# A change to a kernel

A Trainium2 kernel in raw Bass. Each change is traced through the code before it is run; then its result is given, and at the end why.

## The inputs

From the reference program:

~~~python
kernel_name = 'mk_adaln_d1_jaxref_r4_3edea1'
~~~

The reference program's inputs, by name, type and shape:

~~~text
L0_attn_x: float32 [8, 1024, 256]
L0_attn_Wq: float32 [256, 256]
L0_attn_bq: float32 [256]
L0_attn_Wk: float32 [256, 256]
L0_attn_bk: float32 [256]
L0_attn_Wv: float32 [256, 256]
L0_attn_bv: float32 [256]
L0_attn_Wp: float32 [256, 256]
L0_attn_bp: float32 [256]
L0_ffn_wqkv: float32 [2, 256, 1536]
L0_ffn_q_scale: float32 [2, 64]
L0_ffn_k_scale: float32 [2, 64]
L0_ffn_wo: float32 [2, 512, 256]
L0_ffn_ln_g: float32 [2, 256]
L0_ffn_ln_b: float32 [2, 256]
L0_ffn_w1: float32 [2, 256, 1364]
L0_ffn_b1: float32 [2, 1364]
L0_ffn_w2: float32 [2, 682, 256]
L0_ffn_b2: float32 [2, 256]
L0_c: float32 [8, 256]
L0_wmod: float32 [256, 1536]
~~~

## The kernel

This version passes the check below. Parts that the changes do not touch are left out, as marked.

~~~python
from contextlib import ExitStack
import numpy as np
import concourse.bass as bass
from concourse import mybir
F32 = mybir.dt.float32
F32R = mybir.dt.float32r
BF16 = mybir.dt.bfloat16
I32 = mybir.dt.int32
ALU = mybir.AluOpType
ACT = mybir.ActivationFunctionType
AX = mybir.AxisListType
P = 128
B, T, C = 8, 1024, 256
TB = T // P
CK = C // P
# ... lines 16 to 19 left out
G1 = H1 // 4
# ... lines 21 to 77 left out
class Signal:
    def __init__(self, sems, nc, name, per, by=1):
        self.sem, self.per, self.by, self.seen = sems.enter_context(nc.semaphore(name)), per, by, 0
        sems.signals.append(self)
    def at(self, i, n):
        return i * (self.per * self.by) + ((self.per + n) * self.by + 1)
    def before(self, i, n):
        return self.at(i, n - self.per)
class Chain(Signal):
    def start(self, eng, i):
        self.eng, self.i, self.seen = eng, i, 0
    def step(self, ins):
# ... lines 90 to 94 left out
def seed_rsqrt(eng, chain, y, v):
    bits_y, bits_v = y.bitcast(I32), v.bitcast(I32)
    chain.step(eng.tensor_scalar(bits_y, bits_v, 1, None, ALU.logical_shift_right))
    chain.step(eng.tensor_scalar(bits_y, bits_y, -1, 0x5f3759df, ALU.mult, ALU.add))
def newton_rsqrt(eng, chain, y, v, tmp):
    chain.step(eng.tensor_tensor(tmp, y, y, ALU.mult))
    chain.step(eng.scalar_tensor_tensor(out=tmp, in0=tmp, scalar=-0.5, in1=v, op0=ALU.mult, op1=ALU.mult))
    return eng.scalar_tensor_tensor(out=y, in0=tmp, scalar=1.5, in1=y, op0=ALU.add, op1=ALU.mult)
def modulation_stage(nc, sems, c_in, wmod, mod_dram):
    with ExitStack() as ctx:
        sb = lambda name, shape, dt=F32: ctx.enter_context(nc.sbuf_tensor(name, shape, dt))
# ... lines 106 to 126 left out
        stored = sems.enter_context(nc.semaphore("m_stored"))
        steps = Chain(sems, nc, "m_steps", 9)
        prime(nc, sems.signals)
        block = ctx.enter_context(nc.Block())
        @block.sync
        def _(sp):
# ... lines 133 to 135 left out
            sp.dma_start(mod_dram, mod[:, :, :]).then_inc(stored, 16)
            sp.wait_ge(stored, 16)
        @block.gpsimd
# ... lines 139 to 143 left out
        @block.scalar
# ... lines 145 to 147 left out
        @block.tensor
# ... lines 149 to 161 left out
        @block.vector
        def _(dve):
            steps.start(dve, 0)
            dve.wait_ge(exp_done, 1)
            steps.step(dve.tensor_scalar(grown[:, :], grown[:, :], 1.0, None, ALU.add))
            steps.step(dve.reciprocal(grown[:, :], grown[:, :]))
# ... lines 168 to 172 left out
            steps.step(dve.tensor_copy(mod[:, :, :], raw))
            scales, gates = mod[:, 1:5:3, :], mod[:, 2:6:3, :]
            steps.step(dve.tensor_scalar(scales, scales, 1.0, None, ALU.add))
            steps.step(dve.scalar_tensor_tensor(out=size[:, :, :], in0=gates, scalar=-1.0, in1=gates,
                                                op0=ALU.mult, op1=ALU.max))
            steps.step(dve.tensor_scalar(size[:, :, :], size[:, :, :], 0.25, None, ALU.max))
            steps.step(dve.tensor_scalar(sign[:, :, :], gates, 0.0, 2.0, ALU.is_ge, ALU.mult))
            steps.step(dve.tensor_scalar(sign[:, :, :], sign[:, :, :], 1.0, None, ALU.subtract))
            steps.step(dve.tensor_tensor(gates, size[:, :, :], sign[:, :, :], ALU.mult))
# ... lines 182 to 186 left out
NSTEP = len(STEPS1)
LAST = G1 - 1
DIAGONALS = [n for n, (half, s) in enumerate(STEPS1) if s >= 4 * half]
NDIAGONAL = len(DIAGONALS)
SCALE_PIECES = 16
SCALED = 12
# ... lines 193 to 199 stand in the diff
    before = sum(k for other, k in plan.items() if place(other) < place(at))
    return range(before, before + plan.get(at, 0))
UNIT_AT = ((5, 1), (3, 0), (2, 0), (0, 0), (5, 0), (4, 0), (1, 0), (4, 1), (7, 1), (7, 0), (6, 1), (6, 0))
UNITS = [(t, piece, pair) for t, piece in UNIT_AT for pair in range(2)]
assert sorted(UNIT_AT) == [(t, piece) for t in range(TB) for piece in range(t // 4 + 1)]
NUNIT = len(UNITS)
PER_STEP = NUNIT // NSTEP
UNIT_LEAD = 4
def units_at(g, n):
    k = PER_STEP * (n + UNIT_LEAD)
    group, k = (g + 1, k) if k < NUNIT else (g + 2, k - NUNIT)
    return [(group % G1, k + j, group // G1) for j in range(PER_STEP)]
# ... lines 212 to 223 stand in the diff
    units = [(("u", group, k), ahead + later) for group, k, later in units_at(g, n) if mode != "closing" or later == 0]
    fills = [(("s", g, n, 0), ahead)] + units[:1] + [(("s", g, n, 1), ahead)] + units[1:]
    if mode == "body":
        fills += [(what, ahead if g == 0 else 1) for what in PREP_AT.get((g, n), [])]
        fills += [(what, 0) for what in AFTER_AT.get((g, n), [])]
    return fills
def fill_orders():
    in_order = lambda table: [what for at in sorted(table, key=lambda at: ((at[0] - 1) % G1, at[1])) for what in table[at]]
    later_groups = [(g, n) for g in range(1, G1) for n in range(NSTEP)]
    body = [x for g, n in later_groups for x in step_fills(g, n, 0, "body")]
    body += [x for n in range(NSTEP) for x in step_fills(0, n, 1, "body")]
    lead = [(what, 0) for what in in_order(PREP_AT)] + [(("u", 0, k), 0) for k in range(NUNIT)]
    lead += [(("u", 1, k), 0) for k in range(PER_STEP * UNIT_LEAD)]
    lead += [x for n in range(NSTEP) for x in step_fills(0, n, 0, "lead")]
    closing = [x for g, n in later_groups for x in step_fills(g, n, 0, "closing")]
# ... lines 239 to 244 stand in the diff
    groups_first = lambda what: (what[1], what[2:]) if what[0] in "su" else (0, ())
    seen, counts = {}, {}
# ... lines 247 to 252 left out
def fills_before():
    before = {}
    for mode, order in ORDERS.items():
        last = {} if mode == "lead" else {SLOT_OF[what]: (what, at - 1) for what, at in ORDERS["body"]}
        for what, at in order:
            before[mode, what] = last.get(SLOT_OF[what])
            last[SLOT_OF[what]] = (what, at)
    return before
FILL_BEFORE = fills_before()
def attention_stage(nc, sems, x_in, w_in, b_in, mod_dram, x1_dram, f_dram, parts_unused, max_unused, turns):
    with ExitStack() as ctx:
        sb = lambda name, shape, dt=F32: ctx.enter_context(nc.sbuf_tensor(name, shape, dt))
        ps = lambda name, shape, dt=F32: ctx.enter_context(nc.psum_tensor(name, shape, dt))
        sig = lambda name, per, by=1: Signal(sems, nc, name, per, by)
        plain = lambda name: sems.enter_context(nc.semaphore(name))
        NW = 4
        NT = len(TERMS_Q)
        parts_dram = [nc.dram_tensor(f"a_parts_{n}", (2, C, T), F32, kind="Internal").ap() for n in "qk"]
# ... lines 271 to 287 left out
        for name in ("x", "f"):
            norms[name] = dict(stats=sb(f"a_{name}_stats", [P, TB, 6]), aggr=sb(f"a_{name}_aggr", [P, TB, 2]),
                               rstd=sb(f"a_{name}_rstd", [P, TB]), var=sb(f"a_{name}_var", [P, TB]),
# ... lines 291 to 301 stand in the diff
        nm = sb("a_nm", [P, 2, 2, TB])
        m_part = sb("a_m_part", [4 * TB, 2, P], F32R)
# ... lines 304 to 315 left out
        x_loaded = sig("a_x_loaded", 1, 16)
        mod_in_loaded = sig("a_mod_in_loaded", 1, 16)
        x_var = sig("a_x_var", 1)
        x_seeded = sig("a_x_seeded", 1)
        x_rstd = sig("a_x_rstd", 1)
        x_scaled = sig("a_x_scaled", SCALED)
        h_ready = sig("a_h_ready", 1)
        full = {key: sig(f"a_{key[0]}_full{key[1]}", n) for key, n in FILLS_OF.items()}
        read = {key: sig(f"a_{key[0]}_read{key[1]}", n) for key, n in FILLS_OF.items()}
# ... lines 325 to 331 stand in the diff
        max_turned = sig("a_max_turned", G1)
        max_hi = sig("a_max_hi", G1)
        max_taken = sig("a_max_taken", G1)
        NMAX = 4
        max_loaded = [sig(f"a_max_loaded{g}", NMAX, 16) for g in range(G1)]
        mod_loaded = sig("a_mod_loaded", 1, 16)
        xr_loaded = sig("a_xr_loaded", 1, 16)
        cleared = sig("a_cleared", 2 * G1 * NDIAGONAL)
        values_met = sig("a_values_met", G1 * NSTEP)
        out_read = sig("a_out_read", 2 * G1)
        out_turned = sig("a_out_turned", 2 * G1)
        out_taken = sig("a_out_taken", 2 * G1)
        yT_hi = sig("a_yT_hi", CK)
        gated = sig("a_gated", 4)
        biased = sig("a_biased", 1)
        x1_done = sig("a_x1_done", 2)
        f_var = sig("a_f_var", 1)
        f_seeded = sig("a_f_seeded", 1)
        f_rstd = sig("a_f_rstd", 1)
        f_scaled = sig("a_f_scaled", SCALED)
        f_done = sig("a_f_done", 1)
        x1_stored = sig("a_x1_stored", 1, 16)
        f_stored = sig("a_f_stored", 1, 16)
# ... lines 355 to 358 left out
        dve_steps = Chain(sems, nc, "a_dve_steps", 2 * NORM_STEPS + 2 * G1)
# ... lines 360 to 363 left out
        block = ctx.enter_context(nc.Block())
# ... lines 365 to 367 left out
        def run(eng, program):
            program("lead", 0)
# ... lines 370 to 372 left out
        def groups(mode, i):
            if mode == "lead":
                return [(0, 0)]
            later_groups = [(g, i) for g in range(1, G1)]
# ... lines 377 to 382 stand in the diff
        def _(sp):
            sp.dma_start(xl[:, :, :], rows_of(x_in, 0)).then_inc(x_loaded.sem, 16)
# ... lines 385 to 392 left out
            def load_x(a, at):
                _, turned, _, k = slot_of(("xT", CK - 1))
                sp.wait_ge(turned.sem, turned.at(a - 1, k + 1))
                sp.dma_start(xl[:, :, :], rows_of(x_in, at)).then_inc(x_loaded.sem, 16)
# ... lines 397 to 408 stand in the diff
                        rows = parts_dram[w][part, 4 * g * D1:(4 * g + 4) * D1, :]\
                            .rearrange("(p r d) t -> r d p t", r=2, d=D1)
                        for r in range(2):
                            to = st[64 * r + j * D1:64 * r + (j + 1) * D1, 2 * g:2 * g + 2, :]
                            sp.dma_start(to.bitcast(F32), rows[r]).then_inc(stacks_loaded[g].sem, 16)
            def scores_are_met(g, i):
                sp.wait_ge(values_met.sem, values_met.at(i, g * NSTEP))
# ... lines 416 to 433 left out
            def begin_next(a):
                load_x(a + 2, (a + 2) % turns)
# ... lines 436 to 446 stand in the diff
                pass_maxima(0, a + 1)
                scores_are_met(4, a)
# ... lines 449 to 457 left out
            store_parts(0, 0)
            store_parts(1, 0)
# ... lines 460 to 462 left out
            store_parts(2, 0)
            store_parts(3, 0)
            for g in range(1, G1):
# ... lines 466 to 482 left out
        @block.gpsimd
        def _(pool):
# ... lines 485 to 497 left out
            for r in range(2):
                rows = slice(64 * r, 64 * r + 64)
# ... lines 500 to 508 left out
            def modulate(dst, src, name, shift, scale, scaled, done, k, a):
                aggr, rstd = norms[name]["aggr"], norms[name]["rstd"]
                ts = slice(2 * (k % 4), 2 * (k % 4) + 2)
# ... lines 512 to 515 left out
                elif k < SCALED:
# ... lines 517 to 519 left out
                else:
                    pool.wait_ge(scaled.sem, scaled.at(a, SCALED))
                    ins = pool.tensor_tensor(dst[:, ts, :], dst[:, ts, :], shift.broadcast_to([P, 2, C]), ALU.add)
# ... lines 523 to 528 left out
            def modulate_f(k, a):
                modulate(f_t, x1, "f", modb[:, 1:2, :], modb[:, 2:3, :], f_scaled, f_done, k, a)
            def clear_future(g, n, a):
# ... lines 532 to 538 stand in the diff
                if q == 0:
                    pool_steps.start(pool, i)
                    pool.wait_ge(mod_loaded.sem, mod_loaded.at(i, 1))
                    pool.wait_ge(xr_loaded.sem, xr_loaded.at(i, 1))
                    pool_steps.step(pool.tensor_tensor(gate_bp[:, 0, :], modb[:, 0, :], b_p[:, :], ALU.mult))
                    pool_steps.end()
                ts = slice(2 * q, 2 * q + 2)
                ins = pool.tensor_tensor(x1[:, ts, :], x1[:, ts, :], gate_bp[:, :, :].broadcast_to([P, 2, C]), ALU.add)
                if q == 3:
                    ins.then_inc(biased.sem, 1)
            def add_rows(q, i):
                pool.wait_ge(biased.sem, biased.at(i, 1))
                pool.wait_ge(gated.sem, gated.at(i, 2 * (q // 2) + 2))
                ts = slice(2 * q, 2 * q + 2)
                ins = pool.tensor_tensor(x1[:, ts, :], x1[:, ts, :], f_t[:, ts, :], ALU.add)
                if q % 2:
                    ins.then_inc(x1_done.sem, 1)
            def program(mode, i):
                if mode == "lead":
                    for k in range(SCALE_PIECES):
                        modulate_x(k, 1)
                for g, a in groups(mode, i):
                    for n in range(NSTEP):
# ... lines 562 to 566 left out
                        if mode != "lead":
                            for q in BIAS_AT.get((g, n), ()):
                                add_bias(q, i)
                        if mode == "body":
                            for k in pieces_at(X_AT, (g, n)):
                                modulate_x(k, i + 2)
                            for q in ROWS_AT.get((g, n), ()):
                                add_rows(q, i)
                if mode == "closing":
# ... lines 576 to 582 left out
                    pool.tensor_tensor(rows, rows, modb[:, 1:2, :].broadcast_to(shape), ALU.add).then_inc(end_done, 1)
            pool.sem_inc(x_scaled.sem, SCALED)
            run(pool, program)
        def inverse_root(act, chain, name, a):
            n = norms[name]
            act.wait_ge(var_of[name].sem, var_of[name].at(a, 1))
            chain.step(act.activation(n["log"][:, :], n["var"][:, :], ACT.Ln))
            act.activation(n["rstd"][:, :], n["log"][:, :], ACT.Exp, scale=-0.5).then_inc(seeded_of[name].sem, 1)
        @block.scalar
        def _(act):
# ... lines 593 to 598 left out
            def program(mode, i):
                chain = act_lead_steps if mode == "lead" else act_steps
                chain.start(act, 0 if mode == "lead" else i)
# ... lines 602 to 604 left out
                    act.activation(h_hi[:, what[1], :], slot[:, :], ACT.Copy).then_inc(done.sem, 1)
                def qk_high(what, a):
                    _, m, half = what
# ... lines 608 to 619 stand in the diff
                    step = g * NSTEP + n
# ... lines 621 to 629 stand in the diff
                    act.wait_ge(values_met.sem, values_met.at(a, g * NSTEP + (NSTEP if half else 4)))
                    act.wait_ge(out_turned.sem, out_turned.at(a, 2 * g + half))
                    act.activation(o_un[:, :], outp[:, :], ACT.Copy).then_inc(out_read.sem, 1)
                def maxima_high(g, a):
                    act.wait_ge(max_turned.sem, max_turned.at(a, g + 1))
                    for other in range(G1):
# ... lines 636 to 638 left out
                if mode == "lead":
# ... lines 640 to 642 left out
                    for m in MATRICES:
                        for half in range(2):
                            qk_high(("qk", m, half), 0)
# ... lines 646 to 660 stand in the diff
                                    high(what, xT_hi, i + 1)
                                elif what[0] == "qk":
                                    qk_high(what, i + 1)
                            for what in AFTER_AT.get((g, n), []):
                                if what[0] == "yT":
# ... lines 666 to 672 left out
                if mode == "closing":
                    copy_output(LAST, 1, i)
                    for c in range(CK):
                        high(("yT", c), yT_hi, i)
                    inverse_root(act, chain, "f", i)
            run(act, program)
        @block.tensor
        def _(pe):
            pe.wait_ge(const_made, 13)
            pe.wait_ge(lo_split, 1)
            def program(mode, i):
                def fill(what, a):
                    slot, filled, _, _ = slot_of(what)
                    before = FILL_BEFORE[mode, what]
                    if before is not None:
                        other, at = before
# ... lines 689 to 699 left out
                def three(out, lhs, rhs, first, last):
                    for j, (a, b) in enumerate(((0, 0), (0, 1), (1, 0))):
                        mm = pe.matmul(out, lhs[a], rhs[b], start=(first and j == 0), stop=(last and j == 2))
                    return mm
                def project_tokens(what, w, a):
                    slot, filled = fill(what, a)
                    for t in range(2):
                        tok = slice((2 * what[1] + t) * P, (2 * what[1] + t + 1) * P)
# ... lines 708 to 711 left out
                def project_qk(what, a):
# ... lines 713 to 717 left out
                    w, col = m // CK, slice((m % CK) * P, (m % CK + 1) * P)
                    tok = slice(512 * half, 512 * half + 512)
# ... lines 720 to 723 left out
                def prepare(what, a):
# ... lines 725 to 728 left out
                    elif what[0] == "qk":
# ... lines 730 to 732 left out
                def finish(what, a):
                    if what[0] == "yT":
                        if what[1] == 0:
                            pe.wait_ge(out_taken.sem, out_taken.at(a, 2 * G1))
                        turn_chunk(what, y, a)
                    else:
                        if what[1] == 0:
                            for c in range(CK):
                                read_of(("yT", c), a)
                        project_tokens(what, 3, a)
                def add_mask(slot, at, mask, spans):
                    for part, (lo, hi) in enumerate(spans):
                        for r in range(2):
                            rows = slice(64 * r, 64 * r + 64)
                            mm = pe.matmul(slot[:, 512 * r + at + lo:512 * r + at + hi], ident_h[rows, part, :],
                                           mask[rows, part, lo:hi], start=False, stop=(part == 1))
                    return mm
                def first_pass(g, k, a):
                    t, piece, pair = UNITS[k]
                    if k == 0:
                        pe.wait_ge(stacks_loaded[g].sem, stacks_loaded[g].at(a, 4 * NT))
                    slot, filled = fill(("u", g, k), a)
                    cols = min(512, (t + 1) * P - 512 * piece)
                    diagonal = piece == t // 4
                    for r in range(2):
                        rows = slice(64 * r, 64 * r + UROWS)
                        mm = pe.matmul(slot[:, 512 * r:512 * r + cols], q_st[rows, 2 * g + pair, t * P:(t + 1) * P],
                                       k_st[rows, 2 * g + pair, 512 * piece:512 * piece + cols],
                                       start=True, stop=not diagonal)
                    if diagonal:
                        mm = add_mask(slot, cols - P, mask_ts, ((0, P), (64, P)))
                    mm.then_inc(filled.sem, 1)
                def turn_maxima(g, a):
                    pe.wait_ge(nm_done.sem, nm_done.at(a, g + 1))
                    if mode != "lead" or g:
                        taken_g, taken_a = ((g - 1) % G1, a - (g == 0))
# ... lines 769 to 771 left out
                def scores(g, n, pair, a):
                    half, s = STEPS1[n]
                    lo = max(512 * half, P * s)
                    cols = 512 * (half + 1) - lo
                    slot, filled = fill(("s", g, n, pair), a)
                    for r in range(2):
                        rows = slice(64 * r, 64 * r + MROWS)
                        mm = pe.matmul(slot[:, 512 * r:512 * r + cols], k_st[rows, 2 * g + pair, s * P:(s + 1) * P],
                                       q_st[rows, 2 * g + pair, lo:lo + cols], start=True, stop=True)
                    mm.then_inc(filled.sem, 1)
                def meet_values(g, n, a):
                    half, s = STEPS1[n]
                    lo = max(512 * half, P * s) - 512 * half
                    for pair in range(2):
                        read_of(("s", g, n, pair), a)
                    if n in DIAGONALS:
                        pe.wait_ge(cleared.sem, cleared.at(a, 2 * (g * NDIAGONAL + DIAGONALS.index(n)) + 2))
                    if g == 0 and s % 2 == 0 and s >= 4 * half:
                        read_of(("v", s // 2), a)
                    if s == 0:
# ... lines 792 to 798 stand in the diff
                    pe.wait_ge(out_read.sem, out_read.at(a, 2 * g + half + 1))
                    pe.wait_ge(out_taken.sem, out_taken.at(a, 2 * g + half))
                    pe.wait_ge(max_taken.sem, max_taken.at(taken_a, taken_g + 1))
                    for t in range(4):
                        mm = pe.transpose(misc[:, t * P:(t + 1) * P], o_un[:, t * P:(t + 1) * P], ident[:, :])
                    mm.then_inc(out_turned.sem, 1)
                if mode == "lead":
                    for at in sorted(PREP_AT, key=lambda at: ((at[0] - 1) % G1, at[1])):
# ... lines 807 to 813 left out
                for g, a in groups(mode, i):
                    nxt, nxt_a = (g + 1) % G1, a + (g + 1) // G1
                    pe.wait_ge(max_loaded[g].sem, max_loaded[g].at(a, NMAX))
                    for n in range(NSTEP):
# ... lines 818 to 833 stand in the diff
                        if mode == "body":
                            for what in PREP_AT.get((g, n), []):
                                prepare(what, i + 1)
                            for what in AFTER_AT.get((g, n), []):
                                finish(what, i)
# ... lines 839 to 845 stand in the diff
                            finish(what, i)
            run(pe, program)
        @block.vector
        def _(dve):
            def program(mode, i):
                chain = lead_steps if mode == "lead" else dve_steps
                chain.start(dve, 0 if mode == "lead" else i)
                step = chain.step
# ... lines 854 to 857 left out
                def variances(name):
# ... lines 859 to 862 left out
                    step(ins)
                    dve.tensor_scalar(n["var"][:, :], n["aggr"][:, :, 1], LN_EPS, None, ALU.add)\
# ... lines 865 to 881 left out
                       .then_inc(back.sem, 1)
                def qk_low(what, a):
# ... lines 884 to 894 stand in the diff
                    dve.sem_inc(qk_split.sem, 1)
                def take_values(what, a):
                    slot, filled, back, k = slot_of(what)
                    dve.wait_ge(filled.sem, filled.at(a, k + 1))
                    dve.tensor_tensor(v_t[:, 2 * what[1]:2 * what[1] + 2, :, 0:D1],
                                      slot[:, 0:2 * C].rearrange("p (t h d) -> p t h d", t=2, d=D1),
                                      b_v[:, :, :].rearrange("p o (h d) -> p o h d", d=D1)
                                      .broadcast_to([P, 2, H1, D1]), ALU.add).then_inc(back.sem, 1)
                def reduce_unit(g, k, a):
                    t, piece, pair = UNITS[k]
                    slot, filled, back, n = slot_of(("u", g, k))
                    cols = min(512, (t + 1) * P - 512 * piece)
                    dve.wait_ge(filled.sem, filled.at(a, n + 1))
                    dve.reduce_max(mx[:, g % 2, :, pair, piece, t:t + 1],
                                   slot[:, :].rearrange("p (r c) -> p r c", r=2)[:, :, 0:cols], AX.X)\
# ... lines 910 to 921 left out
                def divide_output(g, half, a):
                    dve.wait_ge(out_turned.sem, out_turned.at(a, 2 * g + half + 1))
                    o = misc[:, :].rearrange("p (t h d) -> p t h d", t=4, h=4)
                    step(dve.reciprocal(o_rec[:, :, :], o[:, :, :, D1]))
# ... lines 926 to 929 left out
                def gate(what, a):
                    slot, filled, back, k = slot_of(what)
                    ts = slice(2 * what[1], 2 * what[1] + 2)
# ... lines 933 to 944 left out
                def finish(what, a):
                    if what[0] == "yT":
# ... lines 947 to 949 left out
                def x_statistics(a):
                    dve.wait_ge(x_loaded.sem, x_loaded.at(a, 1))
                    step(statistics("x", xl, range(TB)))
                    variances("x")
                if mode == "lead":
# ... lines 955 to 960 left out
                    step(normalise(xl, xl, "x", range(TB)))
                    dve.wait_ge(mod_in_loaded.sem, mod_in_loaded.at(0, 1))
                    step(dve.tensor_tensor(xl[:, :, :], xl[:, :, :], mod_in[:, 1:2, :].broadcast_to([P, TB, C]),
                                           ALU.mult))
                    dve.tensor_tensor(xl[:, :, :], xl[:, :, :], mod_in[:, 0:1, :].broadcast_to([P, TB, C]),
                                      ALU.add).then_inc(h_ready.sem, 1)
                    for c in range(CK):
                        low(("xT", c), xT_hi, 0)
                    for m in MATRICES:
# ... lines 970 to 984 left out
                for g, a in groups(mode, i):
                    nxt, nxt_a = (g + 1) % G1, a + (g + 1) // G1
                    for n in range(NSTEP):
                        units = [(group, k, a + later) for group, k, later in units_at(g, n)
# ... lines 989 to 997 stand in the diff
                        for group, k, at in units[1:]:
                            reduce_unit(group, k, at)
                        if n == NSTEP - 1 - UNIT_LEAD and has_maxima(mode, g):
                            maxima(nxt, nxt_a)
                        if mode == "body":
                            for what in PREP_AT.get((g, n), []):
                                if what[0] == "xT":
                                    low(what, xT_hi, i + 1)
                                elif what[0] == "qk":
# ... lines 1007 to 1009 left out
                            for what in AFTER_AT.get((g, n), []):
                                finish(what, i)
                            if g == 2 and n < TB:
# ... lines 1013 to 1015 left out
                                if n == TB - 1:
                                    step(ins)
# ... lines 1018 to 1023 left out
                            if (g, n) == (0, 10):
                                step(x1_statistics(1, i))
# ... lines 1026 to 1028 left out
                if mode == "closing":
                    divide_output(LAST, 1, i)
                    for at in sorted(AFTER_AT):
                        for what in AFTER_AT[at]:
# ... lines 1033 to 1035 left out
                    dve.tensor_tensor(x1[:, 4:TB, :], x1[:, 4:TB, :], f_t[:, 4:TB, :], ALU.add)\
                        .then_inc(x1_done.sem, 1)
                    dve.wait_ge(x1_done.sem, x1_done.at(i, 2))
                    step(statistics("f", x1, range(TB)))
# ... lines 1040 to 1043 left out
                    step(normalise(f_t, x1, "f", range(END)))
                    step(dve.tensor_tensor(f_t[:, 0:END, :], f_t[:, 0:END, :],
                                           modb[:, 2:3, :].broadcast_to([P, END, C]), ALU.mult))
                    dve.tensor_tensor(f_t[:, 0:END, :], f_t[:, 0:END, :], modb[:, 1:2, :].broadcast_to([P, END, C]),
                                      ALU.add).then_inc(end_done, 1)
# ... lines 1049 to 1052 left out
NWIN = T // WIN
# ... lines 1054 to 1065 left out
K_RING = 3
HALVES = 2
SPW = 2
SPS = SPW * NWIN
PPS = 2
FIRST = -4
TURN_AT, MEET_AT, OUT_AT = 1, 2, 3
# ... lines 1073 to 1079 left out
def key_slots(w):
    slots = [u % K_RING for _, u in key_blocks(w)]
    return slice(slots[0], slots[-1] + 1, max(slots[-1] - slots[0], 1))
def rotary_tables():
    f = np.float32
    half = np.arange(0, D2, 2, dtype=f)
    freqs = np.arange(T, dtype=f)[:, None] * (f(1.0) / f(10000.0) ** (half / f(D2)))[None, :]
    base = (half + f(0.4 * D2)) / f(1.4 * D2)
    scale = base[None, :] ** ((np.arange(T, dtype=f) - f(T // 2)) / f(WIN // 2))[:, None]
# ... lines 1089 to 1108 left out
        half = {0: 0, 8: 1}.get(s)
# ... lines 1110 to 1149 left out
def reached(eng, sem, n, by=1):
    if n > 0:
        eng.wait_ge(sem, n * by)
class Steps:
    def __init__(self, eng, sem):
        self.eng, self.sem, self.n = eng, sem, 0
    def step(self, ins):
# ... lines 1157 to 1159 left out
def layers_stage(nc, sems, pre, f_in, f_out, tables, weights, mod_dram, x1_dram, turns):
    with ExitStack() as ctx:
        sb = lambda name, shape, dt=F32: ctx.enter_context(nc.sbuf_tensor(f"{pre}_{name}", shape, dt))
        ps = lambda name, shape, dt=F32: ctx.enter_context(nc.psum_tensor(f"{pre}_{name}", shape, dt))
        plain = lambda name: sems.enter_context(nc.semaphore(f"{pre}_{name}"))
# ... lines 1165 to 1203 left out
        e_t = sb("e_t", [P, PPS, 4, WIN])
# ... lines 1205 to 1221 left out
        values_met = plain("values_met")
# ... lines 1223 to 1266 left out
        block = ctx.enter_context(nc.Block())
# ... lines 1268 to 1294 left out
        for n, at in ((0, 4), (1, 6)):
# ... lines 1296 to 1411 left out
        def _(pool):
# ... lines 1413 to 1450 left out
            def share_out(h, j):
                lo = WIN if h // SPW % NWIN == 0 else 0
                pool.wait_ge(share_done, PPS * h + j + 1)
                weights = e[:, h % 2, j, :, lo:]
                pool.tensor_tensor(weights, weights, share[:, h % SPS, 2 * j:2 * j + 2].unsqueeze(2)
                                   .broadcast_to([P, 2, 2 * WIN - lo]), ALU.mult).then_inc(e_done, 1)
# ... lines 1457 to 1472 left out
            def finish(u):
# ... lines 1474 to 1480 left out
                pool.tensor_tensor(rows, rows, x1_l[:, :, :], ALU.add).then_inc(finished, 1)
# ... lines 1482 to 1507 left out
        def _(act):
# ... lines 1509 to 1546 left out
            def exponentials(h, j):
                lo = WIN if h // SPW % NWIN == 0 else 0
                for hh in range(2):
                    at = 2 * j + hh
                    act.wait_ge(tops_done, 2 * PPS * h + at + 1)
                    weights = e[:, h % 2, j, hh, lo:]
                    ins = act.activation(weights, weights, ACT.Exp, scale=-1.0, bias=bias[:, h % SPS, at:at + 1],
                                         accum_out=total[:, h % SPS, at:at + 1])
                ins.then_inc(exp_done, 1)
            def take_turned(h, j):
                act.wait_ge(et_full, PPS * h + j + 1)
                reached(act, values_met, h)
                lo = 1 if h // SPW % NWIN == 0 else 0
# ... lines 1560 to 1562 left out
            def values_hi(w):
                act.wait_ge(values_met, SPW * (w + 1))
# ... lines 1565 to 1596 left out
            for g in frame.range:
                h, before = frame.half(g), frame.half(g - TURN_AT)
# ... lines 1599 to 1653 left out
        def _(pe):
# ... lines 1655 to 1696 left out
            def scores(h):
# ... lines 1698 to 1704 left out
                lo = WIN if w % NWIN == 0 else 0
# ... lines 1706 to 1723 left out
            def meet_values(h):
                w = h // SPW
                pe.wait_ge(et_read, PPS * (h + 1))
                if h % SPW == 0:
                    reached(pe, ot_read, w)
                    taken(pe, ("v", w))
                first = 1 if w % NWIN == 0 else 0
                for j in range(PPS):
                    p = PPS * (h % SPW) + j
                    for hh in range(2):
                        for b, u in key_blocks(w):
                            mm = pe.matmul(bank["ot"][D2 * hh:D2 * (hh + 1), p * WIN:(p + 1) * WIN],
                                           v[:, u % 3, 2 * p + hh, :], e_t[:, j, 2 * hh + b, :],
                                           start=(b == first), stop=(b == 1))
                mm.then_inc(values_met, 1)
# ... lines 1739 to 1772 left out
            for g in frame.range:
# ... lines 1774 to 1777 left out
                before = frame.half(g - TURN_AT)
# ... lines 1779 to 1821 left out
        def _(dve):
            def split_lo(name, n):
                dve.wait_ge(hi_split, n + 1)
                raw, hi, lo = pieces[name][2:5]
                dve.tensor_tensor(lo, raw, hi.bitcast(F32), ALU.subtract).then_inc(lo_split, 1)
            dve.wait_ge(const_made, n_const)
            steps = Steps(dve, dve_steps)
            step = steps.step
            def rows_lo(i, half, c):
                src, back = filled(dve, ("fT", i, half, c))
                dve.wait_ge(f_hi, CK * (2 * i + half) + c + 1)
                cols = slice(1 + 512 * half, 513 + 512 * half)
# ... lines 1834 to 1853 left out
            def nearer_norms(w):
# ... lines 1855 to 1858 left out
                dve.scalar_tensor_tensor(out=inv[:, t, :], in0=inv_tmp[:, :], scalar=1.5, in1=inv[:, t, :],
                                         op0=ALU.add, op1=ALU.mult).then_inc(inv_done, 1)
            def row_tops(h):
# ... lines 1862 to 1865 left out
                lo = WIN if w % NWIN == 0 else 0
# ... lines 1867 to 1879 left out
            def query_lo(w):
                src, back = filled(dve, ("qT", w))
                dve.wait_ge(q_hi, w + 1)
                hi, lo = (x[:, w % 2, :, :].rearrange("p a t -> p (a t)") for x in q_p)
                dve.tensor_tensor(lo, src[:, :], hi.bitcast(F32), ALU.subtract).then_inc(back, 1)
            def key_lo(w):
                src, back = filled(dve, ("kT", w))
                dve.wait_ge(k_hi, w + 1)
                hi, lo = (x[:, :, w % K_RING, :] for x in k_p)
# ... lines 1889 to 1895 left out
            def add_attention(w):
# ... lines 1897 to 1899 left out
                dve.tensor_tensor(fr[:, t, :], src[:, 0:C], fl[:, t, :], ALU.add).then_inc(back, 1)
# ... lines 1901 to 1908 left out
            def moments(u):
# ... lines 1910 to 1918 left out
                dve.tensor_scalar(var[:, :], aggr[:, :, 1], LN_EPS, None, ALU.add).then_inc(var_done, 1)
# ... lines 1920 to 1936 left out
            def gated_products(u, w, rows):
                dve.wait_ge(bias_loaded, 16 * NBIAS * (u // layer_units + 1))
                for m in range(HK):
                    src, back = filled(dve, ("ag", u, m))
                    dve.wait_ge(gelu_done, HK * u + m + 1)
                    dve.scalar_tensor_tensor(out=ag[:, m, 0, :], in0=src[:, 0:UT], scalar=b1_c[:, 0, m:m + 1],
                                             in1=ag[:, m, 1, :], op0=ALU.add, op1=ALU.mult).then_inc(back, 1)
# ... lines 1944 to 1947 left out
            def add_unit(u):
# ... lines 1949 to 1951 left out
                dve.tensor_tensor(rows, src[:, :], rows, ALU.add).then_inc(back, 1)
# ... lines 1953 to 2046 left out
def kernel(**inputs):
# ... lines 2048 to 2051 left out
    for name in _INS:
        arrays[f"in_{name}"] = np.ascontiguousarray(inputs[name])
        ins[name] = nc.dram_tensor(f"in_{name}", arrays[f"in_{name}"].shape, F32, kind="ExternalInput").ap()
# ... lines 2055 to 2060 left out
~~~

## The check

Each version is built for the chip and then run in the instruction-level simulator with its race detector on. The run must end, and the outputs must be finite and agree with the reference within bounds. A version can fail by a data race, a semaphore race, a deadlock, NaN or inf, wrong values, a read of memory that it has not written, or a refusal by the build. The simulator fills memory that was never written with NaN and refuses most reads of bytes that still belong to an earlier tile.

## Change 1, to the kernel above

~~~diff
--- before.py
+++ after.py
@@ -193,7 +193,7 @@
 F_AT = {(1, n): k for n, k in enumerate((1, 1, 1, 1, 3, 3, 3, 3))}
 X_AT = {(3, 4): 3, (3, 5): 3, (3, 6): 3, (3, 7): 2, (0, 2): 1, (0, 4): 2, (0, 5): 2}
 BIAS_AT = {(2, 5): (0,), (2, 6): (1,), (2, 7): (2, 3)}
-ROWS_AT = {(0, 6): (0, 1), (0, 8): (2,), (0, 9): (3,)}
+ROWS_AT = {(0, 7): (0, 1), (0, 9): (2, 3)}
 assert sum(F_AT.values()) == sum(X_AT.values()) == SCALE_PIECES
 def pieces_at(plan, at):
     place = lambda at: ((at[0] - 1) % G1, at[1])
@@ -212,12 +212,12 @@
 PREP_AT = {(1, 0): [("xT", 0), ("xT", 1)]}
 for _n, (_m, _half) in enumerate((m, half) for m in (0, CK, 1, CK + 1) for half in range(2)):
     PREP_AT[1, 1 + _n] = [("qk", _m, _half)]
-for _q, _at in enumerate(((3, 7), (3, 9), (3, 10), (0, 0))):
+for _q, _at in enumerate(((3, 7), (3, 9), (3, 11), (0, 1))):
     PREP_AT[_at] = [("v", _q)]
 MATRICES = (0, CK, 1, CK + 1)
-AFTER_AT = {(0, 3): [("yT", 0), ("yT", 1)]}
+AFTER_AT = {(0, 4): [("yT", 0), ("yT", 1)]}
 for _q in range(4):
-    AFTER_AT[0, 4 + _q] = [("wp", _q)]
+    AFTER_AT[0, 5 + _q] = [("wp", _q)]
 def stream_of(what):
     return {"s": "s", "u": "u", "xT": "prep", "qk": "prep", "v": "prep", "yT": "after", "wp": "after"}[what[0]]
 def step_fills(g, n, ahead, mode):
@@ -239,6 +239,7 @@
     closing += [(what, 0) for what in in_order(AFTER_AT)]
     return {"lead": lead, "body": body, "closing": closing}
 NSLOT = 3
+LAG = 2
 ORDERS = fill_orders()
 SLOT_OF = {what: n % NSLOT for n, (what, _) in enumerate(ORDERS["body"])}
 def fill_counts():
@@ -291,11 +292,11 @@
                                log=sb(f"a_{name}_log", [P, TB]), tmp=sb(f"a_{name}_tmp", [P, TB]))
         h_hi = sb("a_h_hi", [P, CK, T], F32R)
         h_lo = sb("a_h_lo", [P, CK, T], F32R)
-        qk_p = sb("a_qk_p", [P, 2, 2, T], F32R)
+        qk_p = sb("a_qk_p", [P, 2, 2, T // 2], F32R)
         q_st = sb("a_q_st", [P, H1 // 2, T], F32R)
         k_st = sb("a_k_st", [P, H1 // 2, T], F32R)
         v_t = sb("a_v_t", [P, TB, H1, VW])
-        e_t = sb("a_e_t", [P, 2, 4, 512])
+        e_t = sb("a_e_t", [P, LAG + 1, 4, 512])
         w_raw = e_t[:, :, :, :].rearrange("p a b (c n) -> p (a b c) n", n=C)[:, 0:CK * NW, :]\
             .rearrange("p (k w) n -> p k w n", k=CK)
         mx = sb("a_mx", [P, 2, 2, 2, 2, TB])
@@ -325,7 +326,7 @@
         xT_hi = sig("a_xT_hi", CK)
         qk_hi = sig("a_qk_hi", 4 * CK)
         qk_split = sig("a_qk_split", 4 * CK)
-        parts_stored = [sig(f"a_parts_stored{n}", CK, 16) for n in range(2)]
+        parts_stored = [sig(f"a_parts_stored{n}", CK, 16) for n in range(4)]
         stacks_free = sig("a_stacks_free", LAST)
         stacks_loaded = [sig(f"a_stacks_loaded{g}", 4 * NT, 16) for g in range(G1)]
         nm_done = sig("a_nm_done", G1)
@@ -377,6 +378,10 @@
             return later_groups + ([(0, i + 1)] if mode == "body" else [])
         def has_maxima(mode, g):
             return mode != "closing" or g < LAST
+        def staged(j, half, a):
+            if a == 0 and j % 2:
+                return e_t[:, LAG, 2 * half:2 * half + 2, :].bitcast(F32R)
+            return qk_p[:, half, :, :]
         rows_of = lambda dram, i: dram[i].rearrange("(t p) c -> p t c", p=P)
         mod_rows = lambda i, lo, hi: mod_dram[i, lo:hi, :].rearrange("r c -> (r c)").partition_broadcast(P)
         @block.sync
@@ -397,12 +402,14 @@
                 sp.dma_start(mod_in[:, :, :].rearrange("p r c -> p (r c)"), mod_rows(at, 0, 2))\
                   .then_inc(mod_in_loaded.sem, 16)
             def store_parts(j, a):
-                m, stored = MATRICES[j], parts_stored[j % 2]
-                sp.wait_ge(qk_split.sem, qk_split.at(a, 2 * j + 2))
-                sp.dma_start(parts_dram[m // CK][:, (m % CK) * P:(m % CK + 1) * P, :].rearrange("j p t -> p j t"),
-                             qk_p[:, j % 2, :, :].bitcast(F32)).then_inc(stored.sem, 16)
+                m = MATRICES[j]
+                for half in range(2):
+                    sp.wait_ge(qk_split.sem, qk_split.at(a, 2 * j + half + 1))
+                    sp.dma_start(parts_dram[m // CK][:, (m % CK) * P:(m % CK + 1) * P, 512 * half:512 * half + 512]
+                                 .rearrange("j p t -> p j t"), staged(j, half, a).bitcast(F32))\
+                      .then_inc(parts_stored[2 * (j % 2) + half].sem, 16)
             def load_stacks(g, a):
-                for n in range(2):
+                for n in range(4):
                     sp.wait_ge(parts_stored[n].sem, parts_stored[n].at(a, 1 + g // (G1 // CK)))
                 for st, terms, w in ((q_st, TERMS_Q, 0), (k_st, TERMS_K, 1)):
                     for j, part in enumerate(terms):
@@ -436,11 +443,11 @@
                 store_parts(0, a + 1)
                 store_parts(1, a + 1)
                 load_stacks(0, a + 1)
+                store_parts(2, a + 1)
+                store_parts(3, a + 1)
             def later_groups(a, last=False):
                 scores_are_met(2, a)
                 load_stacks(1, a + 1)
-                store_parts(2, a + 1)
-                store_parts(3, a + 1)
                 pass_maxima(3, a)
                 scores_are_met(3, a)
                 load_stacks(2, a + 1)
@@ -532,7 +539,7 @@
                 for pair in range(2):
                     _, _, back, k = slot_of(("s", g, n, pair))
                     pool.wait_ge(back.sem, back.at(a, k + 1))
-                    block = e_t[:, (g * NSTEP + n) % 2, 2 * pair:2 * pair + 2, 0:P]
+                    block = e_t[:, (g * NSTEP + n) % (LAG + 1), 2 * pair:2 * pair + 2, 0:P]
                     pool.affine_select(out=block, in_=block, compare_op=ALU.is_ge, fill=0.0, base=0,
                                        pattern=[[0, 2], [1, P]], channel_multiplier=-1).then_inc(cleared.sem, 1)
             def add_bias(q, i):
@@ -608,12 +615,12 @@
                     j = MATRICES.index(m)
                     slot, filled, _, k = slot_of(what)
                     act.wait_ge(filled.sem, filled.at(a, k + 1))
-                    if half == 0:
-                        stored = parts_stored[j % 2]
-                        act.wait_ge(stored.sem, stored.at(a, j // 2))
-                        if j == 0:
-                            act.wait_ge(stacks_loaded[LAST].sem, stacks_loaded[LAST].at(a, 0))
-                    act.activation(qk_p[:, j % 2, 0, 512 * half:512 * half + 512], slot[:, 0:512], ACT.Identity,
+                    before = j - 2 if a == 0 else j - 1
+                    stored = parts_stored[2 * (before % 2) + half]
+                    act.wait_ge(stored.sem, stored.at(a, before // 2 + 1))
+                    if (j, half) == (0, 0):
+                        act.wait_ge(stacks_loaded[LAST].sem, stacks_loaded[LAST].at(a, 0))
+                    act.activation(staged(j, half, a)[:, 0, :], slot[:, 0:512], ACT.Identity,
                                    bias=b_qk[:, m // CK, m % CK:m % CK + 1]).then_inc(qk_hi.sem, 1)
                 def exponentials(g, n, pair, a):
                     half, s = STEPS1[n]
@@ -621,9 +628,9 @@
                     slot, filled, back, k = slot_of(("s", g, n, pair))
                     act.wait_ge(filled.sem, filled.at(a, k + 1))
                     if pair == 0:
-                        act.wait_ge(values_met.sem, values_met.at(a, step - 1))
+                        act.wait_ge(values_met.sem, values_met.at(a, step - LAG))
                     cols = 512 * (half + 1) - max(512 * half, P * s)
-                    act.activation(e_t[:, step % 2, 2 * pair:2 * pair + 2, 0:cols],
+                    act.activation(e_t[:, step % (LAG + 1), 2 * pair:2 * pair + 2, 0:cols],
                                    slot[:, :].rearrange("p (h t) -> p h t", h=2)[:, :, 0:cols],
                                    ACT.Exp).then_inc(back.sem, 1)
                 def copy_output(g, half, a):
@@ -646,15 +653,17 @@
                     inverse_root(act, chain, "x", 1)
                     maxima_high(0, 0)
                     act.wait_ge(lo_split, 1)
+                    for stored in parts_stored:
+                        act.wait_ge(stored.sem, stored.at(0, CK))
                 for g, a in groups(mode, i):
                     nxt, nxt_a = (g + 1) % G1, a + (g + 1) // G1
                     for n in range(NSTEP):
-                        for pair in range(2):
-                            exponentials(g, n, pair, a)
-                        if n == 0 and mode != "lead":
+                        exponentials(g, n, 0, a)
+                        if n == LAG - 1 and mode != "lead":
                             copy_output((g - 1) % G1, 1, a - (g == 0))
-                        if n == 4:
+                        if n == LAG + 3:
                             copy_output(g, 0, a)
+                        exponentials(g, n, 1, a)
                         if mode == "body":
                             for what in PREP_AT.get((g, n), []):
                                 if what[0] == "xT":
@@ -792,7 +801,7 @@
                         pe.wait_ge(out_read.sem, out_read.at(a, 2 * g + half))
                     for h in range(4):
                         mm = pe.matmul(outp[32 * h:32 * h + VW, lo:512], v_t[:, s, 4 * g + h, :],
-                                       e_t[:, (g * NSTEP + n) % 2, h, 0:512 - lo],
+                                       e_t[:, (g * NSTEP + n) % (LAG + 1), h, 0:512 - lo],
                                        start=(s == 0), stop=(s == 4 * half + 3))
                     mm.then_inc(values_met.sem, 1)
                 def turn_output(g, half, a, taken_g, taken_a):
@@ -818,16 +827,16 @@
                         units = [(group, k, a + later) for group, k, later in units_at(g, n)
                                  if mode != "closing" or later == 0]
                         scores(g, n, 0, a)
+                        if n >= LAG:
+                            meet_values(g, n - LAG, a)
+                        elif mode != "lead":
+                            meet_values((g - 1) % G1, n - LAG + NSTEP, a - (g == 0))
+                        if n == LAG and mode != "lead":
+                            turn_output((g - 1) % G1, 1, a - (g == 0), g, a)
+                        if n == LAG + 4:
+                            turn_output(g, 0, a, g, a)
                         for group, k, at in units[:1]:
                             first_pass(group, k, at)
-                        if n > 0:
-                            meet_values(g, n - 1, a)
-                        elif mode != "lead":
-                            meet_values((g - 1) % G1, NSTEP - 1, a - (g == 0))
-                        if n == 1 and mode != "lead":
-                            turn_output((g - 1) % G1, 1, a - (g == 0), g, a)
-                        if n == 5:
-                            turn_output(g, 0, a, g, a)
                         scores(g, n, 1, a)
                         for group, k, at in units[1:]:
                             first_pass(group, k, at)
@@ -839,7 +848,8 @@
                         if n == 8 and has_maxima(mode, g):
                             turn_maxima(nxt, nxt_a)
                 if mode == "closing":
-                    meet_values(LAST, NSTEP - 1, i)
+                    for n in range(NSTEP - LAG, NSTEP):
+                        meet_values(LAST, n, i)
                     turn_output(LAST, 1, i, LAST, i)
                     for at in sorted(AFTER_AT):
                         for what in AFTER_AT[at]:
@@ -884,11 +894,10 @@
                     _, m, half = what
                     j = MATRICES.index(m)
                     slot, _, back, _ = slot_of(what)
-                    cols = slice(512 * half, 512 * half + 512)
                     dve.wait_ge(qk_hi.sem, qk_hi.at(a, 2 * j + half + 1))
-                    dve.scalar_tensor_tensor(out=qk_p[:, j % 2, 1, cols], in0=slot[:, 0:512],
+                    dve.scalar_tensor_tensor(out=staged(j, half, a)[:, 1, :], in0=slot[:, 0:512],
                                              scalar=b_qk[:, m // CK, m % CK:m % CK + 1],
-                                             in1=qk_p[:, j % 2, 0, cols].bitcast(F32), op0=ALU.add,
+                                             in1=staged(j, half, a)[:, 0, :].bitcast(F32), op0=ALU.add,
                                              op1=ALU.subtract).then_inc(back.sem, 1)
                     name, k = (stream_of(what), SLOT_OF[what]), COUNT_OF[what]
                     dve.wait_ge(read[name].sem, read[name].at(a, k + 1))
@@ -989,9 +998,9 @@
                                  if mode != "closing" or later == 0]
                         for group, k, at in units[:1]:
                             reduce_unit(group, k, at)
-                        if n == 2 and mode != "lead":
+                        if n == LAG + 1 and mode != "lead":
                             divide_output((g - 1) % G1, 1, a - (g == 0))
-                        if n == 6:
+                        if n == LAG + 5:
                             divide_output(g, 0, a)
                         if n == 9 and has_maxima(mode, g):
                             maxima_low(nxt, nxt_a)
~~~

### Trace

1. The hunks, in order.
 - ROWS_AT moves to (0,7) and (0,9).
 - PREP_AT moves v to (3,7), (3,9), (3,11), (0,1). AFTER_AT moves yT to (0,4) and wp to (0,5..8).
 - LAG = 2 is new. `qk_p` becomes [P,2,2,512] and `e_t` becomes [P,3,4,512].
 - `parts_stored` goes from 2 to 4 signals.
 - `staged` is new; at a = 0 with odd j it lies in `e_t` slot 2.
 - `store_parts` issues one DMA per half. `load_stacks` waits on four signals. Stores 2 and 3 move up into `begin_next`.
 - The pool, exp and matmul slot index becomes `% (LAG + 1)`.
 - The `qk_high` waits change. The exp wait becomes `step - LAG`. The lead of the ACT program gains four waits.
 - `copy_output` moves to n = 1 and 5 and sits between the two exps.
 - PE meets step n-2 before `first_pass`. The turns move to n = 2 and 6. The closing meets two steps.
 - DVE reads through `staged`, and the divides move to n = 3 and 7.

2. Space and aliases. `qk_p` loses 8192 bytes per partition and `e_t` gains 8192, so the net is 0. `w_raw` takes rows 0:8 of 256 floats, 2048 floats, which is exactly `e_t` slot 0. Slot 2 holds no raw weights. `staged` gives [P,2,512] in both branches, matching the DRAM slice [128,2,512]. Two more semaphores are used, against the 256 on the core, of which some are reserved; the total used is not printed.

3. Does the exp ring of three hold? Step S writes slot S%3, last read by the meet of S-3. `values_met.at(a, step - LAG)` asks for S-2 meets, indices 0..S-3. For S = 0 it is at(a,-2), which is 46 of the earlier 48, so index 45 has been met. With 48%3 = 0 the slots continue across turns. The pool clear uses the same slot, after `back`, and the diagonal meet waits on `cleared`. A middle trip: step 13 uses slot 1, last used by step 10, and waits for 11 meets.

4. Are staged buffers reused too early at a = 0? j = 0 and 1 give before = -2 and -1, hence at(0,0), already primed. j = 2 waits on signals 0/1 at(0,1), store 0, and reuses `qk_p`. j = 3 waits on signals 2/3 at(0,1), store 1, and reuses slot 2. Then `act.wait_ge(stored.sem, stored.at(0, CK))` covers all four signals before any exp writes slot 2. DVE's low half precedes its DMA through `qk_split`, so it is covered as well.

5. At a >= 1 all j share `qk_p[:, half]`. j = 0 has before = -1, signals 2/3 at(a,0), the previous turn's store 3. For a = 1 the last user of `qk_p` was store 2 of turn 0 instead, on signals 0/1; the lead's wait on all four signals covers it. j = 1 waits for store 0, j = 2 for store 1, j = 3 for store 2. Each signal gets two stores a turn, per = CK = 2, and a second is never issued before the first has landed, so the mixed counts the Trainium skill's DMA page warns of do not arise.

6. Can SP now block? ACT's j = 3 needs store 2, and SP reaches it after stores 0 and 1 and `load_stacks(0)`, which waits at(a,1) on four signals, met by stores 0 and 1. Store 3 ends after (1,8). The following `scores_are_met(2, a)` needs (2,1). The lines between the two calls are left out; SP reaches them after (1,8) instead of (1,4), while maxima for group 2 are only turned at (1,8) and lowered at (1,9). In the lead, lines 460 to 462 are also left out, but ACT's extra waits come after `maxima_high(0, 0)`, so a maxima pass there would not need a later ACT instruction.

7. DRAM hazards of the earlier stores 2 and 3: they overwrite rows read by `load_stacks` 2 and 3 of turn a. ACT's j = 0 wait on `stacks_loaded[LAST].at(a,0)` covers group 3. Group 2's load was waited for by PE at (0,8) before it projected qk at (1,1). `load_stacks(0, a+1)` touches the other chunk.

8. PE against ACT. At n = 1 PE issues scores pair 0, the meet of the earlier group's step 11, then the unit and pair 1. ACT runs exp pair 0, then `copy_output`, which needs that meet, then exp pair 1. The meet needs only step 11's exps and no later ACT instruction. At n = 2 the meet of step 0 has s == 0 and waits `out_read`, given by ACT at n = 1; the turn follows. At n = 5 the meet of step 3 completes four, ACT copies, and PE's meet of step 4 at n = 6 waits for it. PSUM `outp` is therefore never read beside a write. No cycle appears.

9. `misc`: turn at 2, divide at 3; turn at 6, divide at 7; `turn_maxima` at 8, `maxima_low` at 9. `turn_output` waits on `out_taken` and `max_taken`, whose producers come earlier.

10. `v_t` overwritten early? With half 0 as steps 0..3 and half 1 as 4..11 (STEPS1 itself is left out; the n = 4 copy and DIAGONALS agree), tokens s = 0,1 are last used at steps 4,5, met at PE steps 6,7; v0 is projected at the end of (3,7). s = 2,3 are met at 8,9, with v1 at (3,9). s = 4,5 are met at 10,11, with v2 at (3,11). s = 6,7 are met at (0,0),(0,1), with v3 at (0,1). Each projection follows the meet on PE, and the tensor engine page says matmuls start and complete in program order, so `filled` implies the reads are over. New use: `read_of(("v", s // 2), a)` needs v3 at step 10, met at (1,0).

11. `h_hi` is shared by xT and yT through `h_hi[:, what[1], :]`. v3 reads it at (0,1) and yT rewrites it after the fill at (0,4). yT waits `out_taken` 2*G1, given by the divide at (0,3). The next write of `y`, the divide at (0,7), needs PE's turn at (0,6), after yT.

12. Row adds: q 0,1 at (0,7) need `gated` 2, from wp1 at (0,6). q 2,3 at (0,9) need 4, from wp3 at (0,8). DVE's second statistics at (0,10) follow.

13. Fill orders: PE's order s0, u0, s1, u1, prep, after equals `step_fills`. Prep and after stay sorted by place. The last four body fills match the lead's last four, so the wrapped `last` remains right. The closing meets 10 and 11, then copies, turns and divides.

14. Every place examined closes. The riskiest new access is the staging of odd j in `e_t` slot 2, beside the body's reuse of `qk_p` at a = 1; the wait loop over `parts_stored` at(0, CK) closes both. What remains is the unseen SP order and STEPS1. The forecast is a pass.

Verdict before the run: it passes the check (chance of passing: 85 in 100).

### Result

The version passed the check.

## Why change 1 passed

A near version failed with a semaphore race:

~~~text
SemaphoreRace: Activation (I-2913) waits for semaphore $152 a_parts_stored0 >= 81, which can be met by SP (I-303) (incremented it to 81) and also by SP (I-307) (incremented it to 97): on hardware the wait may pass after either.
~~~

From that version to this one:

~~~diff
--- before.py
+++ after.py
@@ -327,5 +327,5 @@
         qk_hi = sig("a_qk_hi", 4 * CK)
         qk_split = sig("a_qk_split", 4 * CK)
-        parts_stored = [sig(f"a_parts_stored{n}", 2 * CK, 16) for n in range(2)]
+        parts_stored = [sig(f"a_parts_stored{n}", CK, 16) for n in range(4)]
         stacks_free = sig("a_stacks_free", LAST)
         stacks_loaded = [sig(f"a_stacks_loaded{g}", 4 * NT, 16) for g in range(G1)]
@@ -408,8 +408,8 @@
                     sp.dma_start(parts_dram[m // CK][:, (m % CK) * P:(m % CK + 1) * P, 512 * half:512 * half + 512]
                                  .rearrange("j p t -> p j t"), staged(j, half, a).bitcast(F32))\
-                      .then_inc(parts_stored[half].sem, 16)
+                      .then_inc(parts_stored[2 * (j % 2) + half].sem, 16)
             def load_stacks(g, a):
-                for n in range(2):
-                    sp.wait_ge(parts_stored[n].sem, parts_stored[n].at(a, 2 * (1 + g // (G1 // CK))))
+                for n in range(4):
+                    sp.wait_ge(parts_stored[n].sem, parts_stored[n].at(a, 1 + g // (G1 // CK)))
                 for st, terms, w in ((q_st, TERMS_Q, 0), (k_st, TERMS_K, 1)):
                     for j, part in enumerate(terms):
@@ -616,5 +616,7 @@
                     slot, filled, _, k = slot_of(what)
                     act.wait_ge(filled.sem, filled.at(a, k + 1))
-                    act.wait_ge(parts_stored[half].sem, parts_stored[half].at(a, max(j - 1, 0) if a == 0 else j))
+                    before = j - 2 if a == 0 else j - 1
+                    stored = parts_stored[2 * (before % 2) + half]
+                    act.wait_ge(stored.sem, stored.at(a, before // 2 + 1))
                     if (j, half) == (0, 0):
                         act.wait_ge(stacks_loaded[LAST].sem, stacks_loaded[LAST].at(a, 0))
@@ -653,5 +655,5 @@
                     act.wait_ge(lo_split, 1)
                     for stored in parts_stored:
-                        act.wait_ge(stored.sem, stored.at(0, 2 * CK))
+                        act.wait_ge(stored.sem, stored.at(0, CK))
                 for g, a in groups(mode, i):
                     nxt, nxt_a = (g + 1) % G1, a + (g + 1) // G1
~~~

The likeliest break was the completion count of the half-wise stores. SP issues store 1 on its `qk_split` wait alone, so at turn 0 stores 0 and 1 can be in flight together.

In the near version both add to `parts_stored[half]`, with per 4. ACT's wait for `j` = 2 asks for n = 1, which is (4 + 1)·16 + 1 = 81. Store 0 brings the semaphore to 81 and store 1 to 97. These are likely I-303 and I-307, and I-2913 likely the wait of `j` = 2, half 0.

The rule comes from the message: a wait must not be one that an increment it does not count can help meet, unless that increment is ordered after those it counts. The Trainium skill's DMA page gives the hardware ground: with two DMAs in flight on one semaphore, early engine completions of the second can fill the first one's count.

`parts_stored[2 * (j % 2) + half]` puts stores 0 and 1 on different semaphores. The same wait is now (2 + 1)·16 + 1 = 49. The next increment there comes from store 2, whose `qk_split` follows that ACT wait.

Later reuse is closed too. For a ≥ 1, `j` = 2 waits for store 1, `j` = 3 for store 2 and `j` = 0 for the previous turn's store 3. The lead's loop at `stored.at(0, CK)` closes turn 0.

The trace in hindsight. The forecast was right. Step 5 decided it: two stores a turn on each signal, the second issued only after the first has landed. That is what the near version lacks; steps 4 and 5 name the waits.

Step 8 is false in "The meet needs only step 11's exps". With the order step 10 assumes, step 11 is half 1, s = 7, a diagonal, so the meet also waits for Pool's `cleared`. Pool's clear waits on `back` of those exps, so the conclusion stands.

Steps 6, 9 and 10 lean on left-out lines: SP's order around `begin_next` and the lead, the increments of `out_taken` and `max_taken`, and `STEPS1`. The pass settles in the simulator that the moved stores 2 and 3 neither hang nor race.

To carry over. When a DMA is split or its buffer ring changed, list for each semaphore which stores can be in flight together; a wait for a partial count is sound only if the next increment on that semaphore is ordered after that wait or after the increments that the wait counts, as with `load_stacks(1, a + 1)` behind `load_stacks(0, a + 1)`.
